# A change to a kernel

A Trainium2 kernel in Tile. Each change is traced through the code before it is run; then its result is given, and at the end why.

## The inputs

From the reference program:

~~~python
kernel_name = 'mk_gnn_ffn_d2_gnn_r16_6a7632'
~~~

The reference program's inputs, by name, type and shape:

~~~text
x: float32 [3125, 256]
src: int32 [50000]
dst: int32 [50000]
L0_gnn_W: float32 [256, 512]
L0_gnn_b: float32 [256]
L0_ffn_Wg: float32 [8, 256]
L0_ffn_bg: float32 [8]
L0_ffn_W1: float32 [8, 1024, 256]
L0_ffn_b1: float32 [8, 1024]
L0_ffn_W2: float32 [8, 256, 1024]
L0_ffn_b2: float32 [8, 256]
L1_gnn_W1: float32 [256, 256]
L1_gnn_W2: float32 [256, 256]
L1_gnn_b: float32 [256]
L1_ffn_router_w: float32 [8, 256]
L1_ffn_w1: float32 [8, 256, 256]
L1_ffn_b1: float32 [8, 256]
L1_ffn_w2: float32 [8, 256, 256]
L1_ffn_b2: float32 [8, 256]
~~~

## The kernel

This version passes the check below. Parts that the changes do not touch are left out, as marked.

~~~python
from contextlib import ExitStack
import concourse.bass as bass
import concourse.tile as tile
from concourse import mybir
from concourse.masks import make_identity
from concourse._compat import with_exitstack
F32 = mybir.dt.float32
F16 = mybir.dt.float16
BF16 = mybir.dt.bfloat16
I32 = mybir.dt.int32
AF = mybir.ActivationFunctionType
OP = mybir.AluOpType
AX = mybir.AxisListType
P = 128
D = 256
N = 3125
T = (N + P - 1) // P
LAST = N - (T - 1) * P
# ... lines 19 to 28 left out
KC = 416
NE = 8
H = 1024
HC = H // P
KD = D // P
EPS = 1e-5
# ... lines 35 to 41 stand in the diff
def tokens(h):
    t0, t1 = HALVES[h]
    return min(t1 * P, N) - t0 * P
def extra(h):
    each = tokens(h) - UNITS[h] * P
    return max(min(-(-each // (SX * P)) * m, (2 * tokens(h) - m * (UNITS[h] * P - SX * P + 1)) // (SX * P))
               for m in range(1, NE + 1))
assert max(extra(h) for h in range(2)) <= XS
W = 4
GT = P // W
GW = (T * GT + P - 1) // P
# ... lines 53 to 56 left out
def groups(n, size, first=0):
    return [(a, min(a + size, n)) for a in range(first, n, size)]
def run(steps):
    while True:
        try:
            next(steps)
        except StopIteration as end:
            return end.value
# ... lines 65 to 71 left out
def gnn_ffn_kernel(ctx: ExitStack, tc: tile.TileContext, x, src_a, src_d, dst_d, dst_row,
# ... lines 73 to 76 left out
    const = ctx.enter_context(tc.tile_pool(name="const", bufs=1))
    keep = ctx.enter_context(tc.tile_pool(name="keep", bufs=1))
    small = ctx.enter_context(tc.tile_pool(name="small", bufs=2))
    psum = ctx.enter_context(tc.tile_pool(name="psum", bufs=2, space=PSUM))
    dram = ctx.enter_context(tc.tile_pool(name="dram", bufs=1, space=bass.MemoryType.DRAM))
    def bank(shape, dtype, tag, bufs=2):
        return psum.tile(shape, dtype, tag=tag, name=tag, bufs=bufs)
    ENGINES = {mybir.EngineType.PE, mybir.EngineType.DVE, mybir.EngineType.Activation,
               mybir.EngineType.Pool, mybir.EngineType.SP}
    in_order = ExitStack()
    in_order.enter_context(tc.manual_schedule(engines=ENGINES))
    X = keep.tile([P, T, D], F32)
# ... lines 89 to 94 left out
    iota_i = const.tile([P, KC], I32)
    nc.gpsimd.iota(iota_i, pattern=[[1, KC]], base=0, channel_multiplier=0)
    ident = const.tile([P, P], F32)
    make_identity(nc, ident)
    lanei = const.tile([P, 1], I32)
    nc.gpsimd.iota(lanei, pattern=[[0, 1]], base=0, channel_multiplier=1 << 12)
    wexp = const.tile([P, GP], I32)
    nc.gpsimd.iota(wexp, pattern=[[8, GP]], base=3, channel_multiplier=0)
    nodei = const.tile([P, T], I32)
# ... lines 104 to 109 stand in the diff
                            pattern=[[1, NE], [-1, NE]], channel_multiplier=0)
    upper = const.tile([P, P], F32)
    nc.gpsimd.memset(upper, 1.0)
    nc.gpsimd.affine_select(out=upper, in_=upper, compare_op=OP.is_gt, fill=0.0, base=0,
                            pattern=[[1, P]], channel_multiplier=-1)
    eps = const.tile([P, 1], F32)
    nc.vector.memset(eps, EPS)
    zero_b = const.tile([P, 2 * D], BF16)
# ... lines 118 to 122 left out
    fi = keep.tile([P, nf], I32)
    nc.vector.memset(fi, 1 << 20)
    iota_f = const.tile([P, KC], F32)
    iota_h = const.tile([P, KC], F16)
    iota_b = const.tile([P, P], BF16)
    before = const.tile([P, NE, NE], BF16)
    upper_b = const.tile([P, P], BF16)
    tile1 = const.tile([P, T, 2], BF16)
    ones_f = const.tile([P, P], F32)
# ... lines 132 to 137 stand in the diff
        nc.vector.tensor_copy(iota_f, iota_i)
        nc.vector.tensor_copy(iota_h, iota_i)
        nc.vector.tensor_copy(iota_b, iota_i[:, :P])
        nc.vector.tensor_copy(before, before_f)
        nc.vector.tensor_copy(upper_b, upper)
        nc.vector.tensor_copy(tile1, iota_i[:, 1:T + 1, None].to_broadcast([P, T, 2]))
        nc.vector.memset(ones_f, 1.0)
# ... lines 145 to 150 stand in the diff
    fconst = of_first.enter_context(tc.tile_pool(name="fconst", bufs=1, side="right", reuse_waits="tile"))
    gWo = fconst.tile([P, KD, D + 2 * NE], F32)
    nc.scalar.dma_start(out=gWo[:, :, :D], in_=gW[:D, :].rearrange("(k p) o -> p k o", p=P))
# ... lines 154 to 159 left out
    fWgt = const.tile([P, KD, NE], F32)
# ... lines 161 to 174 left out
    rWt = const.tile([P, KD, NE], F32)
    nc.scalar.dma_start(out=rWt, in_=rW.rearrange("(k p) e -> p k e", p=P))
    wtab = dram.tile([NB, 2, P], I32, name="wtab")
    deg = keep.tile([P, T], F32)
    has = keep.tile([P, T], F32)
    nbr = keep.tile([P, T], I32)
    chunk = keep.tile([P, T], I32)
    def clear_steps(ytab):
        rows = ytab.shape[0]
        whole = rows // P
        cleared = ytab[:whole * P, :].rearrange("(p r) d -> p r d", p=P)
        for a, b in groups(whole, 8):
            nc.sync.dma_start(out=cleared[:, a:b, :], in_=zeros[:, None, :].to_broadcast([P, b - a, D]))
# ... lines 188 to 197 stand in the diff
    mvx = fconst.tile([P, T, 2], F32)
    dev = fconst.tile([P, T], F32)
    gates = fconst.tile([P, 2, NE], F32)
# ... lines 201 to 261 left out
    xp = of_norm.enter_context(tc.tile_pool(name="front", bufs=1, side="right", reuse_waits="tile"))
# ... lines 263 to 268 left out
    with tc.tile_pool(name="edges", bufs=2, reuse_waits="tile") as ep:
# ... lines 270 to 278 left out
        clears = [c for h in range(2) for c in (clear_steps(tabs1[h][1]),)]
# ... lines 280 to 377 left out
        last = ep.tile([P, T], F32, bufs=1)
# ... lines 379 to 381 left out
        group = ep.tile([P, T], I32, bufs=1)
# ... lines 383 to 400 left out
        assert not any(next(c, 1) is None for c in clears)
# ... lines 402 to 448 left out
        shape = [P, t1 - t0, NE]
        mine = pre[:, t0:t1]
        part = gp.tile([P, HALVES[0][1], NE], F32, name="part")[:, :t1 - t0]
# ... lines 452 to 460 left out
    def gate_of_norm(gp, t0, t1):
        shape = [P, t1 - t0, NE]
        mine = pre[:, t0:t1]
        part = gp.tile([P, HALVES[0][1], NE], F32, name="part")[:, :t1 - t0]
# ... lines 465 to 469 left out
    def store_rows(xtab, h, t0, t1, xn):
        first = HALVES[h][0]
        nc.sync.dma_start(out=xtab[(t0 - first) * P:(t1 - first) * P, :].rearrange("(t p) d -> p t d", p=P),
                          in_=xn[:, :t1 - t0, :])
    def rank_steps(rp, rank, score, a, b):
        shape = [P, rank.shape[1], NE, NE]
        beat = rp.tile(shape, BF16, name="top_beat")[:, a:b]
        tie = rp.tile(shape, BF16, name="top_tie")[:, a:b]
        mine = score[:, a:b, :, None].to_broadcast([P, b - a, NE, NE])
        other = score[:, a:b, None, :].to_broadcast([P, b - a, NE, NE])
        nc.vector.tensor_tensor(beat, other, mine, OP.is_gt)
        yield
        nc.vector.tensor_tensor(tie, other, mine, OP.is_equal)
        yield
        nc.vector.tensor_mul(tie, tie, before[:, None, :, :].to_broadcast([P, b - a, NE, NE]))
        nc.vector.tensor_add(beat, beat, tie)
        yield
# ... lines 487 to 494 stand in the diff
            self.lists = {}
        def column(self, c):
            for (a, b), lists in self.lists.items():
                if a <= c < b:
                    return [x[:, c - a:c - a + 1] for x in lists]
    class Scores:
        def __init__(self, rp, h, score=None):
            n = HALVES[h][1] - HALVES[h][0]
            self.rp, self.n = rp, n
            self.score = rp.tile([P, n, NE], F32, name="score") if score is None else score
            self.rank = rp.tile([P, n, NE], F32, name="top_rank")
            self.ex = rp.tile([P, n, NE], F32, name="ex")
        def exps(self):
            high = self.rp.tile([P, self.n], F32, name="high")
            nc.vector.tensor_reduce(high, self.score, AX.X, OP.max)
            nc.vector.tensor_tensor(self.ex, self.score, high[:, :, None].to_broadcast([P, self.n, NE]), OP.subtract)
            nc.scalar.activation(self.ex, self.ex, AF.Exp)
        def ranked(self, a, b):
            yield from rank_steps(self.rp, self.rank, self.score, a, b)
    def route(*args):
        r = Routed(adds=True)
        for _ in route_steps(r, *args):
            pass
        return r
    def route_steps(r, rp, h, pl, layer, sc=None):
        t0, t1 = HALVES[h]
        n = t1 - t0
        room = float(UNITS[h] * P)
        softmax_first = sc is None
        sc = sc or Scores(rp, h)
        best = rp.tile([P, n, NE], F32, name="best")
        sel = rp.tile([P, n, NE], F32, name="sel")
        if softmax_first:
            nc.vector.tensor_copy(sc.score, pl)
            sc.exps()
            total = rp.tile([P, n], F32, name="total")
            nc.vector.tensor_reduce(total, sc.ex, AX.X, OP.add)
            nc.vector.reciprocal(total, total)
# ... lines 533 to 540 stand in the diff
        selb = rp.tile([P, NE, n], BF16, name="selb")
        nc.vector.tensor_copy(selb, sel.rearrange("p t e -> p e t"))
        yield
        yield
        pp = bank([P, 2, NE, n], F32, "sa", 1)
# ... lines 546 to 572 left out
        r.last = keep.tile([P, NE], F32, tag=f"last{layer}{h}", name="last")
# ... lines 574 to 590 left out
        nc.vector.tensor_sub(one[1], sel, best)
        r.at = keep.tile([P, 2, n], F32, tag=f"at{layer}{h}", name="at")
        for i in range(2):
# ... lines 594 to 596 left out
            nc.vector.tensor_reduce(r.at[:, i, :], got, AX.X, OP.add)
        yield
        r.weight = keep.tile([P, 2, n], F32, tag=f"weight{layer}{h}", name="weight")
        if t1 == T:
# ... lines 601 to 607 stand in the diff
            yield
            yield
        comb = rp.tile([P, n, NE], F32, name="comb")
        nc.vector.scalar_tensor_tensor(comb, sc.rank, 1.5, sc.ex, OP.is_lt, OP.mult)
        total = rp.tile([P, n], F32, name="top_total")
        nc.vector.tensor_reduce(total, comb, AX.X, OP.add)
# ... lines 614 to 616 left out
        yield
        for i in range(2):
            got = rp.tile([P, n, NE], F32, name="got")
# ... lines 620 to 630 stand in the diff
        n = t1 - t0
        nl = c1 - c0
        ati = rp.tile([P, 2, n], I32, name="ati")
        nc.vector.tensor_copy(ati, r.at)
# ... lines 635 to 688 left out
        take = keep.tile([P, nl], I32, tag=f"take{layer}{h}{c0}", name="take")
        whole = rp.tile([P, nl], I32, name="whole")
# ... lines 691 to 706 left out
        r.done = True
    def extra_sets(rp, h, r, layer):
        past = rp.tile([1, XS, NE], F32, name="xpast")
        nc.vector.tensor_tensor(past, iota_f[0:1, :XS, None].to_broadcast([1, XS, NE]),
                                r.last[0:1, None, :].to_broadcast([1, XS, NE]), OP.is_ge)
        who = rp.tile([1, XS], F32, name="who")
        nc.vector.tensor_reduce(who, past, AX.X, OP.add)
        r.expert = keep.tile([1, XS], I32, tag=f"expert{layer}{h}", name="expert")
        nc.vector.tensor_scalar(r.expert, who, float(NE - 1), None, OP.min)
        for _ in list_steps(r, rp, h, layer, FIXED[h], FIXED[h] + XS * SX):
            pass
    def score_steps(sp, h, t0, t1, pl, Wt, xtab, also=None, kept=None, queue=nc.sync):
        first = HALVES[h][0]
        mv = norm_stats(lambda t: X[:, t, :], list(range(t0, t1)), "x")
        yield
        xn = kept if kept is not None else sp.tile([P, 5 if t1 - t0 > 1 else 1, D], F32, name="xn5" if t1 - t0 > 1 else "xn1")
        for t in range(t0, t1):
            normed(xn[:, t - t0, :], X[:, t, :], mv, t - t0)
            if also:
                also(t, xn[:, t - t0, :])
        yield
        yield
        for a, b in groups(t1 - t0, 2):
            pt = bank([P, 2, KD, P], F32, "tr")
            for i in range(a, b):
                for k in range(KD):
                    nc.tensor.transpose(pt[:, i - a, k, :], xn[:, i, k * P:(k + 1) * P], ident)
            hT = sp.tile([P, 2, KD, P], F32, name="hT2", bufs=2)
            nc.scalar.copy(hT[:, :b - a], pt[:, :b - a])
            yield
            yield
            for i in range(a, b):
                for k in range(KD):
                    nc.tensor.matmul(pl[:, t0 + i - first, :], hT[:, i - a, k, :], Wt[:, k, :],
                                     start=(k == 0), stop=(k == KD - 1))
        if kept is None:
            queue.dma_start(out=xtab[(t0 - first) * P:(t1 - first) * P, :].rearrange("(t p) d -> p t d", p=P),
                            in_=xn[:, :t1 - t0, :])
        return xn
    def alone(dma, table, fresh=False):
        group = f"{table.name}{fresh}"
        tc.declare_no_dep(dma.ins, group=group, reason="other rows of the table")
        tc.add_to_no_dep_group(group, dma.ins)
    def sums_of(h, e, x):
        return f"out {h} {e} {x}"
    def fixed(h):
        return [(h, e, None) for e in range(NE)]
    def extras_of(h):
        return [(h, None, x) for x in range(XS)]
    def load_weights(fp, weights, nh, e, got, part):
        W1, b1, W2, b2 = weights
        if part == 0:
            w1 = fp.tile([P, KD, nh * P], F32, name="w1")
            nc.sync.dma_start(out=w1, in_=W1[e].rearrange("e (k p) h -> p (e k) h", p=P))
            bt = fp.tile([P, 1, nh], F32, name="bt", bufs=3)
            nc.sync.dma_start(out=bt, in_=b1[:, e, :])
            got += [w1, bt]
        else:
            w2 = fp.tile([P, nh, D], F32, name="w2")
            nc.sync.dma_start(out=w2, in_=W2[e].rearrange("e (c p) d -> p (e c) d", p=P))
# ... lines 767 to 774 stand in the diff
        who, turned = {}, {}
        taken = {}
        at = [0, 0]
        loads, gathers = [], []
        def units(k):
            h, e, x = sets[k]
            return (UNITS[h] * e, UNITS[h]) if x is None else (FIXED[h] + SX * x, SX)
        def slot():
            for b in beside:
                next(b, None)
        def expert(k):
# ... lines 786 to 788 left out
            if (h, x) not in who:
                mine = [i for g, _, i in sets if g == h and i is not None]
                _, regs = nc.values_load_multi_w_load_instructions(
# ... lines 792 to 796 left out
        def load(k, part):
            if k < len(sets) and len(loaded.setdefault(k, [])) == 2 * part:
                load_weights(fp, weights, nh, expert(k), loaded[k], part)
        for k, (h, e, x) in enumerate(sets):
            c, n = units(k)
            if routed[h].by_place:
                loads.append((k, h, c, n))
            else:
                gathers += [(k, h, c + j) for j in range(n)]
        def take(most, ahead=3):
            while loads and loads[0][0] < len(turned) + ahead and routed[loads[0][1]].done:
                k, h, c, n = loads.pop(0)
# ... lines 809 to 817 stand in the diff
                taken.setdefault(k, []).append(g)
                at[0] += 1
                most -= 1
        def turn(k):
            if k < len(sets):
                n = units(k)[1]
                while len(taken.get(k, ())) < n:
                    take(1)
                if k or nh > 2:
                    turned[k] = fp.tile([P, KD, max(UNITS) * P], F32, name="xs", bufs=1)
                for i in range(KD):
                    px = bank([P, max(UNITS), P], F32, "tr")
# ... lines 830 to 832 left out
                if not routed[sets[k][0]].by_place:
                    at[1] += n
        with tc.manual_schedule(engines=ENGINES):
# ... lines 836 to 849 stand in the diff
                    now[0] = k
                c0, n = units(k)
                w1, bt, w2, b2t = loaded[k]
                hid = first if nh == 2 and k == 0 else fp.tile([P, nh, max(UNITS) * P], F32, name="hid",
                                                               bufs=2 if nh == 2 else 1)
                for c in range(nh):
                    ph = bank([P, max(UNITS) * P], F32, "big")
# ... lines 857 to 866 left out
                slot()
                for j in range(n):
                    py = bank([P, D], F32, "y")
                    for c in range(nh):
                        nc.tensor.matmul(py, hid[:, c, j * P:(j + 1) * P], w2[:, c, :],
                                         start=(c == 0), stop=(c == nh - 1))
                        if c % 2 and c < nh - 1:
                            slot()
                    y = fp.tile([P, D], F32, name="y", bufs=4 if nh > 2 else 10)
                    nc.vector.tensor_add(y, py, b2t)
# ... lines 877 to 892 stand in the diff
                    slot()
                load(k + lead, 1)
            for b in beside:
                for _ in b:
                    pass
    def results(fp, h, ytab, t0, t1, bufs=2):
        first = HALVES[h][0]
        y2 = fp.tile([P, 2, 2, D], F32, name="y2", bufs=bufs)
        whole = min(t1, T - 1)
        if whole > t0:
            nc.sync.dma_start(out=y2[:, :whole - t0],
                              in_=ytab[2 * (t0 - first) * P:2 * (whole - first) * P, :]
                              .rearrange("(t p i) d -> p t i d", p=P, i=2))
        if t1 == T:
            nc.sync.dma_start(out=y2[:LAST, T - 1 - t0],
                              in_=ytab[2 * (T - 1 - first) * P:, :].rearrange("(p i) d -> p i d", i=2))
        return y2
    def combine(h, weight, y2, t0, t):
        n = P if t < T - 1 else LAST
        i0 = t - HALVES[h][0]
        for i in range(2):
            nc.vector.scalar_tensor_tensor(X[:n, t, :], y2[:n, t - t0, i, :], weight[:n, i, i0:i0 + 1],
                                           X[:n, t, :], OP.mult, OP.add)
    def combine_all(fp, h, r, ytab, over):
        for t0, t1 in groups(HALVES[h][1], 2, HALVES[h][0]):
# ... lines 918 to 930 stand in the diff
    some_in = keep.tile([P, T], F32)
    qs = keep.tile([P, GW * P, 2], BF16)
    cs = keep.tile([P, GW * P, 2], BF16)
    def windows():
        with tc.tile_pool(name="windows", bufs=1, reuse_waits="tile") as wp:
# ... lines 936 to 938 left out
            nc.gpsimd.iota(firsti, pattern=[[W, GW * P]], base=0, channel_multiplier=0)
            first = wp.tile([P, GW * P], F16)
# ... lines 941 to 1012 left out
        for _ in range(8):
# ... lines 1014 to 1024 left out
    def count_edges(hp, t0, t1):
# ... lines 1026 to 1039 left out
        for _ in range(4):
            yield
        for i in range(2 * t0, 2 * t1):
# ... lines 1043 to 1045 left out
            if i % 2 == 0:
                at = hp.tile([P, T, P], BF16, name="at")
            g0 = i % 2 * n
            for g in range(0, n, 4):
                pa = bank([P, 4, T, W], F32, "sb" if g % 8 else "sa", 1)
                for j in range(4):
                    nc.tensor.matmul(pa[:, j], hq[:, g + j, :], hc[:, g + j, :], start=True, stop=True)
                nc.scalar.copy(at[:, :, W * (g0 + g):W * (g0 + g + 4)].rearrange("p i (g w) -> p i g w", w=W),
                               pa.rearrange("p g i w -> p i g w"))
                yield
            if i % 2:
                nc.scalar.dma_start(out=atab[t], in_=at.rearrange("p i d -> p (i d)"))
# ... lines 1058 to 1064 stand in the diff
    with tc.tile_pool(name="ffn", bufs=2, reuse_waits="tile") as fp:
        n = HALVES[0][1]
        others = list(range(n, T))
        of_edges = ExitStack()
        eb = of_edges.enter_context(tc.tile_pool(name="edge_rows", bufs=8, reuse_waits="tile"))
        er = {}
        gp_route = ExitStack()
        with tc.tile_pool(name="gnn", bufs=2, reuse_waits="tile") as gp:
# ... lines 1073 to 1093 left out
            rp = gp_route.enter_context(tc.tile_pool(name="route", bufs=1, reuse_waits="tile"))
# ... lines 1095 to 1141 left out
        def first_layer_rest():
            with tc.tile_pool(name="gnn_b", bufs=2, reuse_waits="tile") as gp:
# ... lines 1144 to 1170 left out
                for t0, t1 in spans:
# ... lines 1172 to 1187 left out
                    store_rows(tabs1[1][0], 1, t0, t1, xn)
                    yield
        def beside_first():
            yield from first_layer_rest()
            of_edges.close()
            with tc.tile_pool(name="route", bufs=1, reuse_waits="tile") as rp:
                sc = Scores(rp, 1, pre[:, n:])
                yield from sc.ranked(0, T - n)
                yield from route_steps(routed1[1], rp, 1, None, 1, sc)
# ... lines 1197 to 1203 stand in the diff
                    yield
                for c in clears:
                    for _ in c:
                        pass
            while now[0] <= NE:
                yield
            yield from combine_and_split(0)
        of_first.close()
        kp = ctx.enter_context(tc.tile_pool(name="parts", bufs=1, side="right", reuse_waits="tile"))
        cp = ctx.enter_context(tc.tile_pool(name="comb1", bufs=2, side="right", reuse_waits="tile"))
        stats = kp.tile([P, T, 2], F32)
        parts = kp.tile([P, T, 3, D], BF16)
        def combine_and_split(h):
            for t0, t1 in groups(HALVES[h][1], 2, HALVES[h][0]):
                y2 = results(cp, h, tabs1[h][1], t0, t1)
# ... lines 1219 to 1254 left out
        now = [0]
# ... lines 1256 to 1294 left out
        for t in range(t0, t1):
            nc.vector.scalar_tensor_tensor(X[:, t, :], emb[:, t - t0, :], sq[:, t - t0, :],
                                           X[:, t, :], OP.mult, OP.add)
# ... lines 1298 to 1316 stand in the diff
        gp = finishing.enter_context(tc.tile_pool(name="prod", bufs=1, reuse_waits="tile"))
        sp = finishing.enter_context(tc.tile_pool(name="score2", bufs=1, reuse_waits="tile"))
        with tc.tile_pool(name="ahead2", bufs=2, reuse_waits="tile") as ap2:
            at = {}
            def load(t):
                if t % 8 < 6:
                    at[t] = ap.tile([P, T, P], BF16, name="at")
                else:
                    at[t] = ap2.tile([P, T, P], BF16, name="at2")
                nc.sync.dma_start(out=at[t].rearrange("p i d -> p (i d)"), in_=atab[t])
# ... lines 1327 to 1331 left out
            spans = [g for a, b in HALVES for g in groups(b, 5, a)]
            state = {}
            def finish_steps(t, s):
                t0, t1 = next(g for g in spans if g[0] <= t < g[1])
                if t == t0:
                    state["emb"] = gp.tile([P, 5, D], F32, name="emb", bufs=1)
                    state["sq"] = gp.tile([P, 5, 1], F32, name="sq", bufs=2)
# ... lines 1339 to 1341 left out
                yield from dense_steps(gp, t, s, feat, some_in[:, t:t + 1], state["emb"][:, i, :],
                                       state["sq"][:, i, :])
                if t < t1 - 1:
                    return
                yield from unit_steps(state["emb"], state["sq"], t0, t1)
                h = int(t0 >= HALVES[1][0])
                if t0 == HALVES[h][0]:
                    state["pl"] = bank([P, HALVES[h][1] - t0, NE], F32, "sb", 1)
                queue = nc.scalar if t1 < T else nc.sync
                xn = yield from score_steps(sp, h, t0, t1, state["pl"], rWt, tabs2[h][0], plus_normed,
# ... lines 1352 to 1358 stand in the diff
                    state["place"] = gp.tile([P, 2, t1], I32, name="place")
            due = []
            def place_steps(rp, t0, t1, xn):
# ... lines 1362 to 1373 stand in the diff
                nc.vector.tensor_scalar(sel, rank, 1.5, None, OP.is_lt)
                if t1 == T:
                    nc.vector.tensor_scalar(sel[:, n - 1, :], sel[:, n - 1, :], real, None, OP.mult)
                    nc.vector.tensor_scalar(one[0][:, n - 1, :], one[0][:, n - 1, :], real, None, OP.mult)
                selb = rp.tile([P, NE, n], BF16, name="selb")
                nc.vector.tensor_copy(selb, sel.rearrange("p t e -> p e t"))
                nc.vector.tensor_sub(one[1], sel, one[0])
                yield
                yield
                pp = bank([P, 2, NE, n], F32, "tr")
# ... lines 1384 to 1398 left out
                for i in range(2):
                    got = rp.tile([P, n, NE], F32, name="got")
                    nc.vector.tensor_mul(got, one[i], place.rearrange("p e t -> p t e"))
                    nc.vector.tensor_reduce(to[:, i, :], got, AX.X, OP.add)
# ... lines 1403 to 1408 left out
                for t in range(n):
                    yield
                    for i in range(2):
# ... lines 1412 to 1418 stand in the diff
                for t in range(t0, t1):
                    for i in range(2):
                        alone(nc.gpsimd.indirect_dma_start(
                            out=tabs2[0][0], in_=state["kept"][:, t, :], in_offset=None,
                            out_offset=bass.IndirectOffsetOnAxis(ap=place[:, i, t - t0:t - t0 + 1], axis=0)),
                            tabs2[0][0])
            state["kept"] = gp.tile([P, HALVES[0][1], D], F32, name="kept")
            pairs = groups(T, 2)
            for n, batch in enumerate([pairs[:4]] + [[p] for p in pairs[4:]]):
# ... lines 1428 to 1448 left out
                for a, b in batch:
                    for t in range(a, b):
                        if t == T - 1:
                            last = sums[a][:, 0, :]
                            continue
                        run(finish_steps(t, sums[a][:, t - a, :]))
                        if due and t < T - 2:
                            with tc.tile_pool(name="place", bufs=1, reuse_waits="tile") as rp:
                                run(place_steps(rp, *due.pop()))
                        first = 2 * (t - HALVES[1][0])
                        if 0 <= first < HALVES[0][1]:
                            dispatch(first, first + 2)
        aheads.close()
        fp = aheads.enter_context(tc.tile_pool(name="ffn2", bufs=3, side="right", reuse_waits="tile"))
        def beside_third():
            yield from finish_steps(T - 1, last)
            with tc.tile_pool(name="place", bufs=1, reuse_waits="tile") as rp:
                for one in due:
# ... lines 1467 to 1509 stand in the diff
                    with tc.tile_pool(name="route4", bufs=1, reuse_waits="tile") as rp:
                        extra_sets(rp, h, routed2[h], 2)
                    experts(fp, extras_of(h), routed2, tabs2, weights2, KD, AF.Gelu)
    def to_the_end_by_edges():
        with tc.tile_pool(name="ffn", bufs=2, reuse_waits="tile") as fp:
            combine_all(cp, 1, routed1[1], tabs1[1][1], False)
            for h in range(2):
                with tc.tile_pool(name="route4", bufs=1, reuse_waits="tile") as rp:
                    extra_sets(rp, h, routed1[h], 1)
                experts(fp, extras_of(h), routed1, tabs1, weights1, HC, AF.Relu, fresh=True)
                combine_all(cp, h, routed1[h], tabs1[h][1], True)
        with tc.tile_pool(name="sorted", bufs=1) as op:
# ... lines 1522 to 1524 left out
            with tc.tile_pool(name="sort", bufs=1) as sp:
                def work(tag, dtype, n=CD):
                    return sp.tile([P, KC], dtype, tag=tag, name=tag)[:, :n]
# ... lines 1528 to 1627 left out
            with tc.tile_pool(name="gnn2", bufs=1) as gp:
# ... lines 1629 to 1642 left out
                for k0, k1 in groups(NK, GK):
                    _, at = nc.values_load_multi_w_load_instructions(
                        dtile[0:1, k0:k1], engines=[mybir.EngineType.DVE], min_val=0, max_val=T - 1,
                        skip_runtime_bounds_check_because="a count of tiles, held to T - 1")
                    for k in range(k0, k1):
# ... lines 1648 to 1655 left out
                        into = acc[:, bass.ds(at[k - k0], 1), :]
                        nc.vector.tensor_add(into, into, ps[:, None, :])
                for t0, t1 in groups(T, 5):
# ... lines 1659 to 1661 left out
                    nc.vector.tensor_scalar(some[:, :t1 - t0], acc[:, t0:t1, D:], 0.5, None, OP.is_gt)
                    for t in range(t0, t1):
                        i = t - t0
# ... lines 1665 to 1684 stand in the diff
        to_the_end()
    with fits_all.Else():
        to_the_end_by_edges()
# ... lines 1688 to 1715 left out
def kernel(**inputs):
# ... lines 1717 to 1721 left out
    for name, a in _layout({k: np.asarray(v) for k, v in inputs.items()}).items():
        a = np.ascontiguousarray(a)
        arrays[f"in_{name}"] = a
        args.append(nc.dram_tensor(f"in_{name}", a.shape, mybir.dt.from_np(a.dtype), kind="ExternalInput").ap())
    args.append(nc.dram_tensor("out", [N, D], F32, kind="ExternalOutput").ap())
# ... lines 1727 to 1730 left out
~~~

## The check

Each version is built for the chip and then run in the instruction-level simulator with its race detector on. The run must end, and the outputs must be finite and agree with the reference within bounds. A version can fail by a data race, a semaphore race, a deadlock, NaN or inf, wrong values, a read of memory that it has not written, or a refusal by the build. The simulator fills memory that was never written with NaN and refuses most reads of bytes that still belong to an earlier tile. Tile gives a tile its slot at its first write; tiles of one tag take their slots in the order in which the code first writes them, while other ready work may be reordered; a deadlock over slots is found when the kernel is built.

## Change 1, to the kernel above

~~~diff
--- before.py
+++ after.py
@@ -35,7 +35,6 @@
 assert NK <= KC
 HALVES = ((0, 14), (14, T))
 UNITS = (4, 3)
-LATE = HALVES[0][1] - UNITS[1]
 FIXED = [NE * u for u in UNITS]
 SX = 2
 XS = 10
@@ -104,6 +103,8 @@
     nc.gpsimd.iota(nodei, pattern=[[P, T]], base=0, channel_multiplier=1)
     rowi = const.tile([P, 2], I32)
     nc.gpsimd.iota(rowi, pattern=[[1, 2]], base=0, channel_multiplier=2)
+    upwardi = const.tile([P, NE], I32)
+    nc.gpsimd.iota(upwardi, pattern=[[-1, NE]], base=NE, channel_multiplier=0)
     before_f = const.tile([P, NE, NE], F32)
     nc.gpsimd.memset(before_f, 1.0)
     nc.gpsimd.affine_select(out=before_f, in_=before_f, compare_op=OP.is_gt, fill=0.0, base=0,
@@ -132,6 +133,7 @@
     ones_b = const.tile([P, 1], BF16)
     all_b = const.tile([P, P], BF16)
     row2 = const.tile([P, 2], F32)
+    upward = const.tile([P, NE], F32)
     real = const.tile([P, 1], F32)
     node = const.tile([P, T], F32)
     def constants():
@@ -145,6 +147,7 @@
         nc.vector.memset(ones_b, 1.0)
         nc.vector.memset(all_b, 1.0)
         nc.vector.tensor_copy(row2, rowi)
+        nc.vector.tensor_copy(upward, upwardi)
         nc.vector.tensor_scalar(real, row2[:, 0:1], float(2 * LAST), None, OP.is_lt)
         nc.vector.tensor_copy(node, nodei)
     of_first = ExitStack()
@@ -188,10 +191,10 @@
             yield
         if rows > whole * P:
             nc.sync.dma_start(out=ytab[whole * P:, :], in_=zeros[:rows - whole * P, :])
-    def tables(h, layer, by_place=False):
+    def tables(h, layer, by_place=False, adds=False):
         rows = (FIXED[h] + XS * SX if by_place else HALVES[h][1] - HALVES[h][0]) * P
         return (dram.tile([rows, D], F32, name=f"xtab{layer}{h}{int(by_place)}"),
-                dram.tile([2 * tokens(h), D], F32, name=f"ytab{layer}{h}") if layer == 1 or by_place else None)
+                dram.tile([2 * tokens(h), D], F32, name=f"ytab{layer}{h}") if not adds else None)
     tabs1 = [tables(h, 1) for h in range(2)]
     etab = dram.tile([CD, 2, P], F32, name="etab")
     ztab = dram.tile([T * P, D + NE], F32, name="ztab")
@@ -487,8 +490,9 @@
         nc.vector.tensor_reduce(rank[:, a:b], beat, AX.X, OP.add)
         yield
     class Routed:
-        def __init__(self, by_place=False, part=T, adds=False):
+        def __init__(self, by_place=False, part=T, adds=False, by_expert=False):
             self.by_place = by_place
+            self.by_expert = by_expert
             self.adds = adds
             self.part = part
             self.done = False
@@ -533,8 +537,16 @@
             nc.vector.tensor_mul(sc.ex, sc.ex, total[:, :, None].to_broadcast([P, n, NE]))
             yield
             yield from rank_steps(rp, sc.rank, sc.ex, 0, n)
-        nc.vector.tensor_scalar(best, sc.rank, 0.5, None, OP.is_lt)
         nc.vector.tensor_scalar(sel, sc.rank, 1.5, None, OP.is_lt)
+        if r.by_expert:
+            back = rp.tile([P, n, NE], F32, name="back")
+            lowest = rp.tile([P, n], F32, name="lowest")
+            nc.vector.tensor_tensor(back, sel, upward[:, None, :].to_broadcast([P, n, NE]), OP.mult)
+            nc.vector.tensor_reduce(lowest, back, AX.X, OP.max)
+            nc.vector.tensor_tensor(best, back, lowest[:, :, None].to_broadcast([P, n, NE]), OP.is_equal)
+            yield
+        else:
+            nc.vector.tensor_scalar(best, sc.rank, 0.5, None, OP.is_lt)
         if t1 == T:
             nc.vector.tensor_scalar(sel[:, n - 1, :], sel[:, n - 1, :], real, None, OP.mult)
             nc.vector.tensor_scalar(best[:, n - 1, :], best[:, n - 1, :], real, None, OP.mult)
@@ -601,7 +613,7 @@
             none = rp.tile([P, 1], F32, name="none")
             nc.vector.tensor_scalar(none, real, -float(1 << 15), float(1 << 15), OP.mult, OP.add)
             nc.vector.tensor_scalar(r.at[:, :, n - 1], r.at[:, :, n - 1], none, None, OP.add)
-        if layer == 1:
+        if not r.adds:
             yield from list_steps(r, rp, h, layer, 0, FIXED[h])
         if not softmax_first:
             sc.exps()
@@ -620,11 +632,11 @@
             nc.vector.tensor_mul(got, one[i], comb)
             nc.vector.tensor_reduce(r.weight[:, i, :], got, AX.X, OP.add)
             yield
-        if layer == 1:
+        if r.adds:
+            yield from list_steps(r, rp, h, layer, 0, FIXED[h])
+        elif layer == 1:
             r.weight_x = keep.tile([P, 2, n], F32, tag=f"weightx{h}", name="weight_x")
             nc.vector.scalar_tensor_tensor(r.weight_x, r.at, FIXED[h] * P - 0.5, r.weight, OP.is_gt, OP.mult)
-        else:
-            yield from list_steps(r, rp, h, layer, 0, FIXED[h])
         yield
     def list_steps(r, rp, h, layer, c0, c1):
         t0, t1 = HALVES[h]
@@ -767,8 +779,8 @@
             b2t = fp.tile([P, D], F32, name="b2t", bufs=3)
             nc.sync.dma_start(out=b2t, in_=b2[e, :].to_broadcast([P, D]))
             got += [w2, b2t]
-    def experts(fp, sets, routed, tabs, weights, nh, act, beside=(), fresh=False, early=0, loaded=None,
-                now=None, room=8):
+    def experts(fp, sets, routed, tabs, weights, nh, act, beside=(), fresh=False, loaded=None, now=None,
+                apart=None):
         lead = 2 if nh > 2 else 3
         beside = list(beside)
         loaded = {} if loaded is None else loaded
@@ -809,9 +821,9 @@
                 g = fp.tile([P, max(UNITS), D], F32, name="rows", bufs=4)
                 nc.sync.dma_start(out=g[:, :n], in_=tabs[h][0][c * P:(c + n) * P, :].rearrange("(j p) d -> p j d", p=P))
                 taken[k] = [g[:, i, :] for i in range(n)]
-            while most and gathers and routed[gathers[0][1]].done and at[0] < at[1] + room:
+            while most and gathers and routed[gathers[0][1]].done and at[0] < at[1] + 8:
                 k, h, c = gathers.pop(0)
-                g = fp.tile([P, D], F32, name="g", bufs=room)
+                g = fp.tile([P, D], F32, name="g", bufs=8)
                 nc.gpsimd.indirect_dma_start(
                     out=g, out_offset=None, in_=tabs[h][0],
                     in_offset=bass.IndirectOffsetOnAxis(ap=routed[h].column(c)[0], axis=0))
@@ -836,14 +848,12 @@
             if nh == 2:
                 turned[0] = fp.tile([P, KD, max(UNITS) * P], F32, name="xs", bufs=1)
                 first = fp.tile([P, nh, max(UNITS) * P], F32, name="hid", bufs=2)
-            for _ in range(early):
-                slot()
             take(units(0)[1], 1)
             for k in range(lead):
                 load(k, 0)
                 load(k, 1)
                 if k == 0:
-                    take(room)
+                    take(8)
             turn(0)
             for k, (h, e, x) in enumerate(sets):
                 if now is not None:
@@ -877,16 +887,18 @@
                     to = routed[h].column(c0 + j)
                     into = bass.IndirectOffsetOnAxis(ap=to[1], axis=0)
                     if not routed[h].adds:
-                        alone(nc.gpsimd.indirect_dma_start(
+                        dma = nc.gpsimd.indirect_dma_start(
                             out=tabs[h][1], out_offset=into, in_=y, in_offset=None,
-                            bounds_check=2 * tokens(h) - 1, oob_is_err=False), tabs[h][1], fresh)
+                            bounds_check=2 * tokens(h) - 1, oob_is_err=False)
+                        alone(dma, tabs[h][1], fresh)
+                        if apart and k == len(sets) - 1:
+                            tc.declare_no_dep(dma.ins, group=apart, reason="other rows")
                     else:
                         nc.scalar.activation(y, y, AF.Identity, scale=to[2])
                         dma = nc.gpsimd.indirect_dma_start(
                             out=out, out_offset=into, in_=y, in_offset=None,
                             bounds_check=N - 1, compute_op=OP.add)
-                        for group in (sums_of(h, e, x), "stores"):
-                            tc.declare_no_dep(dma.ins, group=group, reason="other rows")
+                        tc.declare_no_dep(dma.ins, group=sums_of(h, e, x), reason="other rows")
                         tc.add_to_no_dep_group(sums_of(h, e, x), dma.ins)
                     if nh > 2 or j % 2:
                         take(1)
@@ -918,13 +930,12 @@
             y2 = results(fp, h, ytab, t0, t1)
             for t in range(t0, t1):
                 combine(h, r.weight_x if over else r.weight, y2, t0, t)
-    def store(t0, t1, queue):
+    def store(t0, t1):
         whole = min(t1, T - 1)
         if whole > t0:
-            yield queue.dma_start(out=out[t0 * P:whole * P, :].rearrange("(t p) d -> p t d", p=P),
-                                  in_=X[:, t0:whole, :])
+            nc.sync.dma_start(out=out[t0 * P:whole * P, :].rearrange("(t p) d -> p t d", p=P), in_=X[:, t0:whole, :])
         if t1 == T:
-            yield queue.dma_start(out=out[(T - 1) * P:, :], in_=X[:LAST, T - 1, :])
+            nc.sync.dma_start(out=out[(T - 1) * P:, :], in_=X[:LAST, T - 1, :])
     atab = dram.tile([T, P, T * P], BF16, name="atab")
     itab = dram.tile([GW * P, W], F32, name="itab")
     missed = keep.tile([1, 1], F32)
@@ -1058,7 +1069,8 @@
     weights1 = (fW1, fb1, fW2, fb2)
     weights2 = (mw1, mb1, mw2, mb2)
     tabs2 = [tables(h, 2, not h) for h in range(2)]
-    placed = dram.tile([FIXED[1] * P, D], F32, name="placed")
+    placed = tabs1[0][1]
+    assert FIXED[1] * P <= placed.shape[0]
     routed1 = [None, Routed()]
     into = keep.tile([P, GW, W], F32)
     mv2 = keep.tile([P, T, 2], F32)
@@ -1197,7 +1209,7 @@
             yield from windows()
             with tc.tile_pool(name="onehots", bufs=2, reuse_waits="tile") as hp:
                 yield from total_in(hp, into)
-                clears = [c for table in (*tabs2[0], placed) for c in (clear_steps(table),)]
+                clears = [c for table in (tabs2[0][0], tabs2[0][1], tabs2[1][1]) for c in (clear_steps(table),)]
                 for i, _ in enumerate(count_edges(hp, 0, T)):
                     if i % 10 == 9 and clears and next(clears[0], 0) == 0:
                         clears.pop(0)
@@ -1298,19 +1310,18 @@
     def plus_normed(t, xn):
         nc.gpsimd.tensor_add(X[:, t, :], X[:, t, :], xn)
     spares = []
-    def spare_rows():
+    def spare_rows(pool):
         spares.clear()
         for h in range(2):
-            each = keep.tile([P, FIXED[h] + XS * SX], I32, tag=f"spare{h}", name="spare")
-            base = (LATE if h else HALVES[1][0]) * P
+            each = pool.tile([P, FIXED[h] + XS * SX], I32, name=f"spare{h}", bufs=1)
+            base = HALVES[1 - h][0] * P
             nc.gpsimd.iota(each[:, :FIXED[h]].rearrange("p (e u) -> p e u", e=NE), pattern=[[0, NE], [P, UNITS[h]]],
                            base=base, channel_multiplier=1)
             nc.gpsimd.iota(each[:, FIXED[h]:].rearrange("p (e u) -> p e u", e=XS), pattern=[[0, XS], [P, SX]],
                            base=base, channel_multiplier=1)
             spares.append(each)
     def to_the_end():
-        routed2 = [Routed(True, 4), Routed(True, adds=True)]
-        spare_rows()
+        routed2 = [Routed(True, 3), Routed(True, by_expert=True)]
         aheads = ExitStack()
         ap = aheads.enter_context(tc.tile_pool(name="ahead", bufs=6, side="right", reuse_waits="tile"))
         finishing = ExitStack()
@@ -1352,7 +1363,6 @@
                                             state["kept"][:, t0:t1, :] if h == 0 else None, queue)
                 if h == 1:
                     due.append((t0, t1, xn))
-                    list(store(t0, t1, queue))
                 if h == 0 and t1 == HALVES[0][1]:
                     with tc.tile_pool(name="route2", bufs=1, reuse_waits="tile") as rp:
                         run(route_steps(routed2[0], rp, 0, state["pl"], 2))
@@ -1362,12 +1372,13 @@
                 a, n = t0 - HALVES[1][0], t1 - t0
                 room = float(UNITS[1] * P)
                 if a == 0:
+                    state["scores"] = Scores(keep, 1)
                     state["next"] = gp.tile([P, NE], F32, name="next")
                     nc.vector.tensor_scalar(state["next"], iota_f[:, :NE], room, None, OP.mult)
-                score_ = rp.tile([P, n, NE], F32, name="score")
-                nc.vector.tensor_copy(score_, state["pl"][:, a:a + n, :])
-                rank = rp.tile([P, n, NE], F32, name="rank")
-                yield from rank_steps(rp, rank, score_, 0, n)
+                sc = state["scores"]
+                nc.vector.tensor_copy(sc.score[:, a:a + n], state["pl"][:, a:a + n, :])
+                yield from rank_steps(rp, sc.rank, sc.score, a, a + n)
+                rank = sc.rank[:, a:a + n]
                 one = [rp.tile([P, n, NE], F32, name=name) for name in ("best", "second")]
                 nc.vector.tensor_scalar(one[0], rank, 0.5, None, OP.is_lt)
                 sel = rp.tile([P, n, NE], F32, name="sel")
@@ -1412,7 +1423,7 @@
                         alone(nc.gpsimd.indirect_dma_start(
                             out=placed, in_=xn[:, t, :], in_offset=None,
                             out_offset=bass.IndirectOffsetOnAxis(ap=toi[:, i, t:t + 1], axis=0),
-                            bounds_check=FIXED[1] * P - 1, oob_is_err=False), placed)
+                            bounds_check=FIXED[1] * P - 1, oob_is_err=False), placed, True)
             def dispatch(t0, t1):
                 place = state["place"][:, :, t0:t1]
                 tc.keep_in_program_order(nc.vector.tensor_copy(place, routed2[0].at[:, :, t0:t1]))
@@ -1467,43 +1478,73 @@
                     yield from place_steps(rp, *one)
             finishing.close()
             with tc.tile_pool(name="route3", bufs=1, reuse_waits="tile") as rp:
-                yield from route_steps(routed2[1], rp, 1, state["pl"], 2)
+                yield from route_steps(routed2[1], rp, 1, None, 2, state["scores"])
+        def one_result(pool, t0, t1, i):
+            first = HALVES[1][0]
+            y1 = pool.tile([P, t1 - t0, D], F32, name=f"result{i}_{t0}")
+            whole = min(t1, T - 1)
+            ytab = tabs2[1][1]
+            dmas = [nc.sync.dma_start(out=y1[:, :whole - t0],
+                                      in_=ytab[2 * (t0 - first) * P:2 * (whole - first) * P, :]
+                                      .rearrange("(t p i) d -> p t i d", p=P, i=2)[:, :, i, :])]
+            if t1 == T:
+                dmas.append(nc.sync.dma_start(out=y1[:LAST, T - 1 - t0],
+                                              in_=ytab[2 * (T - 1 - first) * P:, :]
+                                              .rearrange("(p i) d -> p i d", i=2)[:, i, :]))
+            return y1, dmas
         def beside_fourth():
             while now2[0] <= NE:
                 yield
+            pools.append(lasts.enter_context(tc.tile_pool(name="last", bufs=1, reuse_waits="tile")))
             with tc.tile_pool(name="behind", bufs=1, reuse_waits="tile") as zp:
-                spans = groups(LATE, 2) + groups(HALVES[0][1], 2, LATE)
+                spans = groups(HALVES[0][1], 2)
                 ahead = []
-                for i, (t0, t1) in enumerate(spans):
-                    while len(ahead) < min(4, len(spans) - i):
-                        ahead.append(results(zp, 0, tabs2[0][1], *spans[i + len(ahead)], 4))
-                    if i == 0:
-                        for _ in range(10):
+                for k in range(NE + 1, 2 * NE):
+                    while now2[0] < k:
+                        yield
+                    due_now, ahead = ahead, []
+                    for t0, t1 in [spans.pop(0) for _ in range(min(len(spans), 2 if k == NE + 1 else 1))]:
+                        ahead.append((t0, t1, results(zp, 0, tabs2[0][1], t0, t1, 4)))
+                    if k == 2 * NE - 1:
+                        for t0, t1 in last_spans:
+                            y1s.append(one_result(pools[0], t0, t1, 0))
+                            for dma in y1s[-1][1]:
+                                tc.add_to_no_dep_group("first results", dma.ins)
+                    yield
+                    for t0, t1, y2 in due_now:
+                        for t in range(t0, t1):
+                            combine(0, routed2[0].weight, y2, t0, t)
                             yield
-                    y2 = ahead.pop(0)
+                        store(t0, t1)
+                        yield
+                assert not spans and not ahead
+        now2, y1s, pools, lasts = [0], [], [], ExitStack()
+        last_spans = groups(T, 3, HALVES[1][0])
+        experts(fp, fixed(0) + fixed(1), routed2, [tabs2[0], (placed, tabs2[1][1])], weights2, KD, AF.Gelu,
+                [beside_third(), beside_fourth()], now=now2, apart="first results")
+        with tc.manual_schedule(engines=ENGINES):
+            for i in range(2):
+                if i:
+                    y1s = [one_result(pools[0], t0, t1, 1) for t0, t1 in last_spans]
+                for (t0, t1), (y1, _) in zip(last_spans, y1s):
                     for t in range(t0, t1):
-                        combine(0, routed2[0].weight, y2, t0, t)
-                        yield
-                    if t0 < LATE:
-                        for dma in store(t0, t1, nc.sync):
-                            for e in range(NE):
-                                tc.declare_no_dep(dma.ins, group=sums_of(1, e, None), reason="other rows")
-                            tc.add_to_no_dep_group("stores", dma.ins)
-                    yield
-                    yield
-        now2 = [0]
-        experts(fp, fixed(0) + fixed(1), routed2, [tabs2[0], (placed, None)], weights2, KD, AF.Gelu,
-                [beside_third(), beside_fourth()], now=now2)
-        list(store(LATE, HALVES[0][1], nc.sync))
+                        n, c = P if t < T - 1 else LAST, t - HALVES[1][0]
+                        nc.vector.scalar_tensor_tensor(X[:n, t, :], y1[:n, t - t0, :],
+                                                       routed2[1].weight[:n, i, c:c + 1], X[:n, t, :],
+                                                       OP.mult, OP.add)
+                    if i:
+                        store(t0, t1)
         over = small.tile([1, 1], F32, name="over2")
         nc.vector.tensor_add(over, routed2[0].over, routed2[1].over)
         over_i = small.tile([1, 1], I32, name="over_i")
         nc.vector.tensor_copy(over_i, over)
+        lasts.close()
         aheads.close()
         more = nc.values_load(over_i[0:1, 0:1], min_val=0, max_val=2 * XS,
                               skip_runtime_bounds_check_because="extra sets of two halves")
         with tc.If(more > 0):
             with tc.tile_pool(name="ffn2", bufs=3, reuse_waits="tile") as fp:
+                spare_rows(fp)
                 routed2[1].by_place = False
                 for h in range(2):
                     routed2[h].adds = True
@@ -1665,20 +1706,21 @@
                         run(dense_steps(gp, t, acc[:, t, :D], feat[:, t, :], some[:, i, :], emb[:, i, :],
                                         sq[:, i, :]))
                     run(unit_steps(emb, sq, t0, t1))
-        tabs2 = [tables(h, 2) for h in range(2)]
-        spare_rows()
-        routed2 = []
-        for h, (a, b) in enumerate(HALVES):
-            with tc.tile_pool(name="score2", bufs=2, reuse_waits="tile") as sp, tc.tile_pool(name="route2", bufs=1, reuse_waits="tile") as rp:
-                pl = bank([P, b - a, NE], F32, "sb", 1)
-                for t0, t1 in groups(b, 5, a):
-                    run(score_steps(sp, h, t0, t1, pl, rWt, tabs2[h][0], plus_normed))
-                    list(store(t0, t1, nc.sync))
-                routed2.append(route(rp, h, pl, 2))
-                extra_sets(rp, h, routed2[h], 2)
-        with tc.tile_pool(name="ffn2", bufs=3, reuse_waits="tile") as fp:
-            for h in range(2):
-                experts(fp, fixed(h) + extras_of(h), routed2, tabs2, weights2, KD, AF.Gelu)
+        tabs2 = [tables(h, 2, adds=True) for h in range(2)]
+        with tc.tile_pool(name="spares", bufs=1, reuse_waits="tile") as pool:
+            spare_rows(pool)
+            routed2 = []
+            for h, (a, b) in enumerate(HALVES):
+                with tc.tile_pool(name="score2", bufs=2, reuse_waits="tile") as sp, tc.tile_pool(name="route2", bufs=1, reuse_waits="tile") as rp:
+                    pl = bank([P, b - a, NE], F32, "sb", 1)
+                    for t0, t1 in groups(b, 5, a):
+                        run(score_steps(sp, h, t0, t1, pl, rWt, tabs2[h][0], plus_normed))
+                        store(t0, t1)
+                    routed2.append(route(rp, h, pl, 2))
+                    extra_sets(rp, h, routed2[h], 2)
+            with tc.tile_pool(name="ffn2", bufs=3, reuse_waits="tile") as fp:
+                for h in range(2):
+                    experts(fp, fixed(h) + extras_of(h), routed2, tabs2, weights2, KD, AF.Gelu)
     other = nc.values_load(unfit_i[0:1, 0:1], min_val=0, max_val=E + 2 * XS,
                            skip_runtime_bounds_check_because="edges and sets that do not fit")
     with tc.If(other == 0) as fits_all:
~~~

### Trace

1. Hunks in diff order.
 - `LATE` goes. `upwardi`/`upward`, two [P, 8] constants, arrive.
 - `tables` gets `adds`; a ytab is now made for half 1 of layer 2.
 - `Routed` gets `by_expert`; `route_steps` picks `best` as the lowest selected expert in that mode.
 - `list_steps` now precedes the weights for every `not r.adds` routing.
 - `experts` loses `early` and `room` and gains `apart`.
 - The "stores" group is removed; `store` becomes a plain function.
 - `placed` becomes `tabs1[0][1]`; the cleared tables change.
 - `spare_rows` takes a pool.
 - `place_steps` ranks into `Scores(keep, 1)`.
 - Half 1 of layer 2 is scattered to ytab21, read back by `one_result` and combined, then stored.
 - The edges branch gets a "spares" pool.

2. Constants. T = 25, LAST = 53, half 1 has 11 tiles and 3125 − 1792 = 1333 tokens. `pattern=[[-1, NE]], base=NE` gives 8,7,…,1. `upward` is copied inside `constants()` beside `row2`, which the same code already relies on. Two selected experts give `back` two distinct positive values; `lowest` is the larger, thus the lower index, and unselected entries are 0, so `is_equal` marks exactly one. The masking by `real` for tile 24 follows for both `sel` and `best`. The values are correct.

3. Does the different meaning of i = 0 upset the placing? `place_steps` keeps `rank < 0.5` for its own `one[0]`, but the rows come from `selb`, built from `sel` alone. A token's row under an expert is the same whichever i it carries. `r.at` and `r.weight` in `route_steps` both use the new `one`, and `one[1] = sel - best`. The pairs agree.

4. Scores. `Scores(keep, 1)` makes three [P, 11, 8] fp32 tiles of 352 bytes. Spans of half 1 are (14,19), (19,24), (24,25), so a = 0, 5, 10 and n = 5, 5, 1: `sc.score` and `sc.rank` are written over all 11 columns before `route_steps(..., None, 2, state["scores"])`, since `beside_third` runs the last place step first. With `sc` given, `pl=None` is not touched and `sc.exps()` fills `ex` before `comb` reads it. Omitting the softmax total changes nothing if the top-two sum normalises `comb`; those lines (614 to 616) are left out, but layer 1 half 1 uses this same path.

5. `list_steps` before weights for `routed2[0]`. Could the list need `r.weight`? Only the adding path uses `to[2]`. Lines 635 to 688 and 691 to 706 are left out, so whether `spares` is touched only under `adds` is not printed; the extras set `adds = True` after `spare_rows(fp)`, and the edges branch calls `spare_rows(pool)` before `route`. The effect of `part` 4 → 3 is also left out.

6. `placed = tabs1[0][1]`: 2·1792 = 3584 rows against 24·128 = 3072, so the assert holds. Stale content: the layer-1 ytab was cleared, then scattered with finite values, so an unfilled row is finite, not NaN. Ordering: layer-1 scatters are in group "ytab10False"; the placing scatters use `alone(..., placed, True)`, group "ytab10True", so the dependencies on the old scatters and on the reads in `combine_and_split(0)` stay. The only other users of the True group are the extras in the Else branch, which excludes this one.

7. Clears. ytab21 has 2666 rows: 20 whole blocks (3 DMAs) plus `zeros[:106]`. Any row not scattered to reads zero. The drain loop `for c in clears` finishes all three tables.

8. `beside_fourth`, by hand. Spans: 7. k = 9 pops 2, k = 10 to 14 pop 1 each: 7. At k = 15, `ahead` is empty after `due_now` takes span 7, so `assert not spans and not ahead` holds. At most 3 `y2` are live out of 4. Reads of ytab20 start once `now2` = 9, after half 0's scatters of sets 0 to 7 are emitted.

9. Pool order. Could "last" open at k = 9 while "route3" is still open? `r.done` now precedes the weight yields. But `turn(8)` could only finish in the passing code when the whole old list was done, near the end of `route_steps`; the new path drops the softmax yield and the four of `rank_steps` and adds about three. `beside_third` therefore ends about as early, with set 8's slots in hand. "behind" opens after "last" and closes before `lasts.close()`.

10. The riskiest access: the i = 0 reads, with `declare_no_dep(dma.ins, group=apart)` on set 15's scatters. The reads are emitted only when `now2[0]` reaches 15, after set 14's scatters, so they depend on all sets through 14 (and on any scatter of set 15 already emitted). Can set 15, expert 7, write an i = 0 row? Two experts are always selected and i = 0 is the lower, so expert 7 is always i = 1. Destination rows are 2·token + i and the reads take `[:, :, 0, :]`. The bytes are disjoint. The i = 1 reads come after `experts`, are not in the group, and wait on every scatter. The Trainium skill's DMA page says only a full completion count shows the data landed; those waits come from the kept dependencies.

11. Read shapes. Spans (14,17), (17,20), (20,23), (23,25). The last reads rows 2304:2560 for one tile, then 2560:2666 as 53 pairs into `y1[:53, 1]`; the combine uses `[:n]`, so partitions past 53 are never read. Each i sums to 11 KiB, with separate names per i and span, so 22 KiB in "last" plus 16 KiB in "behind". "prod" and "score2", with `kept` alone 14 KiB plus `emb`, are freed before. The whole space total cannot be formed.

12. Stores. Half 0: seven spans in `beside_fourth`; half 1: four spans after i = 1. All rows of `out` are written once, before the extras add to it under ordinary dependencies; removing "stores" only adds order. Spare bases 1792 and 0 lie in `out`, all stored by then.

13. Queue waits. On SP, reads at k = 15 wait for Pool scatters of earlier sets, with no weight load behind them. Stores wait for VectorE combines whose y2 loads were issued one set earlier. No cycle appears.

14. Weighing: no fault is followed to an end. The riskiest access is the unordered i = 0 read beside set 15's scatter, closed by `best` = lowest expert. What remains is SBUF space and left-out lines. The version is expected to pass.

Verdict before the run: it passes the check (chance of passing: 82 in 100).

### Result

The version passed the check.

## Why change 1 passed

A near version produced NaN or inf:

~~~text
NonfiniteError: placed_1196 has 29696 nan elements, 30.208333333333332%
~~~

From that version to this one:

~~~diff
--- before.py
+++ after.py
@@ -1070,5 +1070,6 @@
     weights2 = (mw1, mb1, mw2, mb2)
     tabs2 = [tables(h, 2, not h) for h in range(2)]
-    placed = dram.tile([FIXED[1] * P, D], F32, name="placed")
+    placed = tabs1[0][1]
+    assert FIXED[1] * P <= placed.shape[0]
     routed1 = [None, Routed()]
     into = keep.tile([P, GW, W], F32)
@@ -1423,5 +1424,5 @@
                             out=placed, in_=xn[:, t, :], in_offset=None,
                             out_offset=bass.IndirectOffsetOnAxis(ap=toi[:, i, t:t + 1], axis=0),
-                            bounds_check=FIXED[1] * P - 1, oob_is_err=False), placed)
+                            bounds_check=FIXED[1] * P - 1, oob_is_err=False), placed, True)
             def dispatch(t0, t1):
                 place = state["place"][:, :, t0:t1]
~~~

The easiest place to break is the row that no token reaches. The clears near `count_edges` no longer include `placed`: they now cover `tabs2[0][0]`, `tabs2[0][1]` and `tabs2[1][1]`. Yet `take` loads whole units, so rows that were never scattered are read too.

`placed = tabs1[0][1]` closes this. That table has 2·1792 = 3584 rows, and its earlier `clear_steps` writes zeros over all 28 blocks of 128 rows. Layer 1 then scatters into it, so an unfilled row among the 3072 used is finite.

The near version kept a separate `placed` tile with no clear. Its message counts 29696 NaN elements at 30.208333%, that is, 116 rows of 256 in 98304 elements. Those are 384 rows, the size of one load of `UNITS[1]` = 3 units. The read is likely that load, since the message names only the tensor.

The shared table brings a second point. Without `True`, the placing scatters would join the layer-1 scatters' no-dependency group and lose their own wait on those scatters; the reads in `combine_and_split(0)` between them might then still order the rewritten rows (not run). The deciding rule, that unwritten memory is NaN, comes from the check's description.

On a chip. No chip run of this version is shown, and a pass in the simulator leaves that open.

The trace in hindsight. The forecast was right, and step 6 decided it: "an unfilled row is finite, not NaN". It also saw why the `True` group keeps the old scatters ordered.

The count in step 9, "adds about three", holds: the `by_expert` branch adds one `yield`, and `if not softmax_first` adds two. Separately, the printed tail after the list grows from one `yield` to six. That step's timing was a guess, and the pass settles its pool doubt for this build.

Steps 4 and 5 rested partly on left-out lines: the weight normalisation, what `list_steps` does with `spares`, and the effect of the changed `part`. Step 11 formed no space total; the build accepted it. Step 10's disjoint rows agree with the clean run, though the destinations of unfilled list slots are in left-out lines.

To carry over. When a scratch table loses its clear and is aliased to an older table, check that the older one is fully written over every row later read in bulk. Check also that the new writes stay outside the older writes' no-dependency group.
